# Third phase of the GNN stack: FFN residual and second bias moved from PE accumulation to a PE transpose plus VectorE adds, with ScalarE, VectorE and PE steps reordered

A Trainium2 kernel in raw Bass, reviewed for correctness before it was run.

## The reference

~~~python
import numpy as np
import jax
import jax.numpy as jnp
def _softmax(x, axis=-1):
    return jax.nn.softmax(x, axis=axis)
def _gelu(x):
    return jax.nn.gelu(x, approximate=True)
def _silu(x):
    return jax.nn.silu(x)
def _sigmoid(x):
    return jax.nn.sigmoid(x)
def _layernorm(x, axis=-1, eps=1e-5):
    m = jnp.mean(x, axis=axis, keepdims=True)
    v = jnp.var(x, axis=axis, keepdims=True)
    return (x - m) / jnp.sqrt(v + eps)
def _scatter_add(tgt, idx, src, axis=0):
    return tgt.at[idx].add(src)
def _segment_sum(src, seg, n):
    return jax.ops.segment_sum(src, seg, n)
kernel_name = 'mk_adj_resnorm_d4_adj_512_6e130a'
def setup_inputs(seed: int = 0):
    np.random.seed(seed)
    _w = jnp.asarray
    def _rec_inputs():
        import jax
        import jax.numpy as jnp
        _gk = jax.random.key(seed)
        x = -0.000929 + 1 * jax.random.normal(jax.random.fold_in(_gk, 1), (128, 64, 512), jnp.float32)
        _a = jax.random.bernoulli(jax.random.fold_in(_gk, 2), 0.125, (64, 64))
        adj = _a.astype(jnp.int32)
        return x, adj
    x, adj = _rec_inputs()
    def _L0_gnn_setup():
        import jax, jax.numpy as jnp
        import numpy as np
        B, K, DIN, DOUT = (32, 64, 512, 512)
        key = jax.random.key(seed)
        k1, k2, k3, k4 = jax.random.split(key, 4)
        x = jax.random.normal(k1, (B, K, DIN), dtype=jnp.float32)
        adj = jax.random.randint(k2, (K, K), 0, 2, dtype=jnp.int32)
        W = jax.random.normal(k3, (DOUT, 2 * DIN), dtype=jnp.float32) * 0.02
        b = jax.random.normal(k4, (DOUT,), dtype=jnp.float32) * 0.02
        return {'x': x, 'adj': adj, 'W': W, 'b': b}
    _L0_gnn_all = _L0_gnn_setup()
    _L0_gnn_in = {k: v for k, v in _L0_gnn_all.items() if k in ('W', 'b', )}
    del _L0_gnn_all
    def _L1_gnn_setup():
        import jax, jax.numpy as jnp
        import numpy as np
        LEAKY_ALPHA = 0.01
        NEG_INF = -1000000000.0
        LN_EPS = 1e-05
        def _gat_heads(x, adj, W, a):
            O = W.shape[-1]
            Wh = jnp.einsum('bnf,hfo->bhno', x, W)
            f1 = jnp.einsum('bhno,ho->bhn', Wh, a[:, :O])
            f2 = jnp.einsum('bhno,ho->bhn', Wh, a[:, O:])
            e = f1[:, :, :, None] + f2[:, :, None, :]
            e = jnp.where(e > 0, e, LEAKY_ALPHA * e)
            e = jnp.where(adj[None, None] > 0, e, NEG_INF)
            attn = jax.nn.softmax(e, axis=-1)
            return jnp.einsum('bhnm,bhmo->bhno', attn, Wh)
        key = jax.random.key(seed)
        ks = jax.random.split(key, 10)
        B, N, F_in, F_hid, H, F_out, D_ff = (8, 2048, 512, 512, 4, 512, 512)
        s = 0.05
        return {'enc_inputs': jax.random.normal(ks[0], (B, N, F_in), jnp.float32), 'adj': jax.random.randint(ks[1], (N, N), 0, 2, jnp.int32), 'W_heads': jax.random.normal(ks[2], (H, F_in, F_hid), jnp.float32) * s, 'a_heads': jax.random.normal(ks[3], (H, 2 * F_hid), jnp.float32) * s, 'W_out': jax.random.normal(ks[4], (H * F_hid, F_out), jnp.float32) * s, 'a_out': jax.random.normal(ks[5], (2 * F_out,), jnp.float32) * s, 'w1': jax.random.normal(ks[6], (F_out, D_ff), jnp.float32) * s, 'b1': jnp.zeros((D_ff,), jnp.float32), 'w2': jax.random.normal(ks[7], (D_ff, F_out), jnp.float32) * s, 'b2': jnp.zeros((F_out,), jnp.float32), 'ln_gamma': jnp.ones((F_out,), jnp.float32), 'ln_beta': jnp.zeros((F_out,), jnp.float32)}
    _L1_gnn_all = _L1_gnn_setup()
    _L1_gnn_in = {k: v for k, v in _L1_gnn_all.items() if k in ('W_heads', 'a_heads', 'W_out', 'a_out', 'w1', 'b1', 'w2', 'b2', 'ln_gamma', 'ln_beta', )}
    del _L1_gnn_all
    def _L2_gnn_setup():
        import jax, jax.numpy as jnp
        import numpy as np
        B, N, D = (8, 2048, 512)
        NEG_SLOPE = 0.2
        key = jax.random.key(seed)
        k1, k2, k3, k4, k5 = jax.random.split(key, 5)
        x = jax.random.normal(k1, (B, N, D), dtype=jnp.float32)
        adj = jax.random.randint(k2, (N, N), 0, 2, dtype=jnp.int32)
        adj = jnp.maximum(adj, jnp.eye(N, dtype=jnp.int32))
        W = jax.random.normal(k3, (D, D), dtype=jnp.float32) * (1.0 / np.sqrt(D))
        a_src = jax.random.normal(k4, (D,), dtype=jnp.float32) * (1.0 / np.sqrt(D))
        a_dst = jax.random.normal(k5, (D,), dtype=jnp.float32) * (1.0 / np.sqrt(D))
        return {'x': x, 'adj': adj, 'W': W, 'a_src': a_src, 'a_dst': a_dst}
    _L2_gnn_all = _L2_gnn_setup()
    _L2_gnn_in = {k: v for k, v in _L2_gnn_all.items() if k in ('W', 'a_src', 'a_dst', )}
    del _L2_gnn_all
    def _L3_gnn_setup():
        import jax, jax.numpy as jnp
        import numpy as np
        B, N, D = (8, 2048, 512)
        NEG_SLOPE = 0.2
        key = jax.random.key(seed)
        k1, k2, k3, k4, k5 = jax.random.split(key, 5)
        x = jax.random.normal(k1, (B, N, D), dtype=jnp.float32)
        adj = jax.random.randint(k2, (N, N), 0, 2, dtype=jnp.int32)
        adj = jnp.maximum(adj, jnp.eye(N, dtype=jnp.int32))
        W = jax.random.normal(k3, (D, D), dtype=jnp.float32) * (1.0 / np.sqrt(D))
        a_src = jax.random.normal(k4, (D,), dtype=jnp.float32) * (1.0 / np.sqrt(D))
        a_dst = jax.random.normal(k5, (D,), dtype=jnp.float32) * (1.0 / np.sqrt(D))
        return {'x': x, 'adj': adj, 'W': W, 'a_src': a_src, 'a_dst': a_dst}
    _L3_gnn_all = _L3_gnn_setup()
    _L3_gnn_in = {k: v for k, v in _L3_gnn_all.items() if k in ('W', 'a_src', 'a_dst', )}
    del _L3_gnn_all
    return {
        "x": x,
        "adj": adj,
        "L0_gnn_W": _L0_gnn_in["W"],
        "L0_gnn_b": _L0_gnn_in["b"],
        "L1_gnn_W_heads": _L1_gnn_in["W_heads"],
        "L1_gnn_a_heads": _L1_gnn_in["a_heads"],
        "L1_gnn_W_out": _L1_gnn_in["W_out"],
        "L1_gnn_a_out": _L1_gnn_in["a_out"],
        "L1_gnn_w1": _L1_gnn_in["w1"],
        "L1_gnn_b1": _L1_gnn_in["b1"],
        "L1_gnn_w2": _L1_gnn_in["w2"],
        "L1_gnn_b2": _L1_gnn_in["b2"],
        "L1_gnn_ln_gamma": _L1_gnn_in["ln_gamma"],
        "L1_gnn_ln_beta": _L1_gnn_in["ln_beta"],
        "L2_gnn_W": _L2_gnn_in["W"],
        "L2_gnn_a_src": _L2_gnn_in["a_src"],
        "L2_gnn_a_dst": _L2_gnn_in["a_dst"],
        "L3_gnn_W": _L3_gnn_in["W"],
        "L3_gnn_a_src": _L3_gnn_in["a_src"],
        "L3_gnn_a_dst": _L3_gnn_in["a_dst"],
    }
def reference(x, adj, L0_gnn_W, L0_gnn_b, L1_gnn_W_heads, L1_gnn_a_heads, L1_gnn_W_out, L1_gnn_a_out, L1_gnn_w1, L1_gnn_b1, L1_gnn_w2, L1_gnn_b2, L1_gnn_ln_gamma, L1_gnn_ln_beta, L2_gnn_W, L2_gnn_a_src, L2_gnn_a_dst, L3_gnn_W, L3_gnn_a_src, L3_gnn_a_dst):
    import jax
    import jax.numpy as jnp
    def _L0_gnn_ref(x, adj, W, b):
        import jax, jax.numpy as jnp
        import numpy as np
        B, K, DIN, DOUT = (32, 64, 512, 512)
        Din = x.shape[-1]
        Wi, Wj = (W[:, :Din], W[:, Din:])
        mi = jnp.einsum('bkd,od->bko', x, Wi)
        mj = jnp.einsum('bkd,od->bko', x, Wj)
        a = adj.astype(x.dtype)
        deg = a.sum(axis=1)
        out = deg[None, :, None] * (mi + b) + jnp.einsum('ij,bjo->bio', a, mj)
        return out
    def _L1_gnn_ref(enc_inputs, adj, W_heads, a_heads, W_out, a_out, w1, b1, w2, b2, ln_gamma, ln_beta):
        import jax, jax.numpy as jnp
        import numpy as np
        LEAKY_ALPHA = 0.01
        NEG_INF = -1000000000.0
        LN_EPS = 1e-05
        def _gat_heads(x, adj, W, a):
            O = W.shape[-1]
            Wh = jnp.einsum('bnf,hfo->bhno', x, W)
            f1 = jnp.einsum('bhno,ho->bhn', Wh, a[:, :O])
            f2 = jnp.einsum('bhno,ho->bhn', Wh, a[:, O:])
            e = f1[:, :, :, None] + f2[:, :, None, :]
            e = jnp.where(e > 0, e, LEAKY_ALPHA * e)
            e = jnp.where(adj[None, None] > 0, e, NEG_INF)
            attn = jax.nn.softmax(e, axis=-1)
            return jnp.einsum('bhnm,bhmo->bhno', attn, Wh)
        B, N, _ = enc_inputs.shape
        h = jax.nn.elu(_gat_heads(enc_inputs, adj, W_heads, a_heads))
        h = jnp.transpose(h, (0, 2, 1, 3)).reshape(B, N, -1)
        out = _gat_heads(h, adj, W_out[None], a_out[None])[:, 0]
        out = jax.nn.elu(out)
        ffn = jnp.maximum(out @ w1 + b1, 0.0) @ w2 + b2
        y = ffn + out
        mu = jnp.mean(y, axis=-1, keepdims=True)
        var = jnp.var(y, axis=-1, keepdims=True)
        return (y - mu) / jnp.sqrt(var + LN_EPS) * ln_gamma + ln_beta
    def _L2_gnn_ref(x, adj, W, a_src, a_dst):
        import jax, jax.numpy as jnp
        import numpy as np
        B, N, D = (8, 2048, 512)
        NEG_SLOPE = 0.2
        Wh = jnp.einsum('bnd,de->bne', x, W)
        e_src = jnp.einsum('bnd,d->bn', Wh, a_src)
        e_dst = jnp.einsum('bnd,d->bn', Wh, a_dst)
        logits = e_src[:, :, None] + e_dst[:, None, :]
        logits = jnp.where(logits >= 0, logits, NEG_SLOPE * logits)
        mask = (adj == 0)[None, :, :]
        logits = jnp.where(mask, -jnp.inf, logits)
        attn = jax.nn.softmax(logits, axis=-1)
        attn = jnp.nan_to_num(attn, nan=0.0)
        out = jnp.einsum('bnm,bmd->bnd', attn, Wh)
        return out
    def _L3_gnn_ref(x, adj, W, a_src, a_dst):
        import jax, jax.numpy as jnp
        import numpy as np
        B, N, D = (8, 2048, 512)
        NEG_SLOPE = 0.2
        Wh = jnp.einsum('bnd,de->bne', x, W)
        e_src = jnp.einsum('bnd,d->bn', Wh, a_src)
        e_dst = jnp.einsum('bnd,d->bn', Wh, a_dst)
        logits = e_src[:, :, None] + e_dst[:, None, :]
        logits = jnp.where(logits >= 0, logits, NEG_SLOPE * logits)
        mask = (adj == 0)[None, :, :]
        logits = jnp.where(mask, -jnp.inf, logits)
        attn = jax.nn.softmax(logits, axis=-1)
        attn = jnp.nan_to_num(attn, nan=0.0)
        out = jnp.einsum('bnm,bmd->bnd', attn, Wh)
        return out
    x = _layernorm(x + _L0_gnn_ref(x, adj, L0_gnn_W, L0_gnn_b), axis=-1)
    x = _layernorm(x + _L1_gnn_ref(x, adj, L1_gnn_W_heads, L1_gnn_a_heads, L1_gnn_W_out, L1_gnn_a_out, L1_gnn_w1, L1_gnn_b1, L1_gnn_w2, L1_gnn_b2, L1_gnn_ln_gamma, L1_gnn_ln_beta), axis=-1)
    x = _layernorm(x + _L2_gnn_ref(x, adj, L2_gnn_W, L2_gnn_a_src, L2_gnn_a_dst), axis=-1)
    x = _layernorm(x + _L3_gnn_ref(x, adj, L3_gnn_W, L3_gnn_a_src, L3_gnn_a_dst), axis=-1)
    return x
_drawn_inputs = setup_inputs
def setup_inputs(seed=0):
    import zlib
    import numpy as np
    out = dict(_drawn_inputs(seed))
    spreads = {'L1_gnn_b1': (0.0, 0.1),
     'L1_gnn_b2': (0.0, 0.1),
     'L1_gnn_ln_gamma': (1.0, 0.2),
     'L1_gnn_ln_beta': (0.0, 0.1)}
    factors = {}
    for name, (base, spread) in spreads.items():
        noise = np.random.default_rng([zlib.crc32(name.encode()), seed]).standard_normal(out[name].shape)
        drawn = base * np.exp(spread * noise) if base else spread * noise
        out[name] = jnp.asarray(drawn.astype(out[name].dtype))
    for name, factor in factors.items():
        out[name] = (out[name] * factor).astype(out[name].dtype)
    return out
~~~

## The kernel before

This version passed the check below.

Parts that the change does not touch are left out, as marked.

~~~python
from contextlib import ExitStack
import concourse.bass as bass
from concourse import mybir
F32 = mybir.dt.float32
F32R = mybir.dt.float32r
I32 = mybir.dt.int32
ALU = mybir.AluOpType
ACT = mybir.ActivationFunctionType
AX_X = mybir.AxisListType.X
P = 128
D = 512
KC = D // P
NODES = 64
HEADS = 4
LN_EPS = 1e-5
SLOPE_L1 = 0.01
SLOPE_L23 = 0.2
MASKED_L1 = -1e9
MASKED_L23 = -3e38
def ge(eng, sem, value):
    if not isinstance(value, int) or value > 0:
        eng.wait_ge(sem, value)
# ... lines 23 to 34 left out
class Attention:
    def __init__(self, nc, ctx, name, heads, slope, scores_psum, turned_psum, mask=None):
        def sb(n, shape, dt=F32):
            return ctx.enter_context(nc.sbuf_tensor(f"{name}_{n}", shape, dt))
        def sem(n):
            return ctx.enter_context(nc.semaphore(f"{name}_{n}"))
# ... lines 41 to 120 left out
    def pool_prob(self, nc, pool, t, gate=None):
# ... lines 122 to 130 left out
        ins.then_inc(self.prob_ready, 1)
    def pe_turn(self, nc, pe, t, ident):
        pe.wait_ge(self.prob_ready, t + 1)
        ge(pe, self.turned_ready, 2 * t)
        for h in range(self.heads):
            ins = nc.tensor.transpose(self.turned_psum[:, h, :],
                                      self.prob[:, h, :, :].rearrange("p g j -> p (g j)"), ident[:])
        ins.then_inc(self.turned_done, 1)
    def act_turned(self, nc, act, t):
        act.wait_ge(self.turned_done, t + 1)
# ... lines 141 to 145 left out
class Norm:
    def __init__(self, nc, ctx, name, shifted=False):
        def sb(n, shape):
            return ctx.enter_context(nc.sbuf_tensor(f"{name}_{n}", shape, F32))
        def sem(n):
            return ctx.enter_context(nc.semaphore(f"{name}_{n}"))
# ... lines 152 to 158 left out
        if shifted:
            self.less = sb("less", [P, 1])
            self.less_ready, self.shift_ready = sem("less_ready"), sem("shift_ready")
    def dve_stats(self, nc, dve, t, x):
        nc.vector.bn_stats(self.stats[:], x).then_inc(self.stats_ready, 1)
    def dve_mean(self, nc, dve, t, used):
        dve.wait_ge(self.stats_ready, t + 1)
        ge(dve, used, t)
        ge(dve, self.shift_ready, t)
        nc.vector.memset(self.pause[:], 0.0)
        nc.vector.bn_aggr(self.mv[:], self.stats[:]).then_inc(self.mv_ready, 1)
    def pool_rstd(self, nc, pool, t, used, consts):
        pool.wait_ge(self.mv_ready, t + 1)
        nc.gpsimd.tensor_tensor(self.veps[:], self.mv[:, 1:2], consts[:, 0:1], ALU.add
                                ).then_inc(self.veps_ready, 1)
# ... lines 174 to 185 left out
def gnn_stack_kernel(nc, x, adj, W0T, b0, Wh, ah, Wo, ao, w1, b1, w2, b2, gamma, beta,
                     W2, a2s, a2d, W3, a3s, a3d, out):
    B, N, _ = x.shape
    T = B * N // P
    x_rows = x.rearrange("b n d -> (b n) d")
    out_rows = out.rearrange("b n d -> (b n) d")
    x1_rows = nc.dram_tensor("x1_scratch", (B * N, D), F32).ap()
    att_rows = nc.dram_tensor("att_scratch", (T * P, D), F32).ap()
# ... lines 194 to 197 left out
    with ExitStack() as top:
        def sb(n, shape, dt=F32):
            return top.enter_context(nc.sbuf_tensor(n, shape, dt))
        def sem(n):
            return top.enter_context(nc.semaphore(n))
        NQ = 2 * HEADS * KC
# ... lines 204 to 212 left out
        big_hi = held.enter_context(nc.sbuf_tensor("big_hi", [P, NQ, D], F32R))
        big_lo = held.enter_context(nc.sbuf_tensor("big_lo", [P, NQ, D], F32R))
        att_stored = sem("att_stored")
        stage_loaded = sem("stage_loaded")
        with ExitStack() as ctx:
            def sb(n, shape, dt=F32):
                return ctx.enter_context(nc.sbuf_tensor(n, shape, dt))
            def sem(n):
                return ctx.enter_context(nc.semaphore(n))
            XR, UN = 4, 4
# ... lines 223 to 238 left out
            mixed = [[ctx.enter_context(nc.psum_tensor(f"mixed{b}{k}", [P, 2, 2 * P], F32)) for k in range(2)]
                     for b in range(2)]
            main = [ctx.enter_context(nc.psum_tensor(f"main{b}", [P, D], F32)) for b in range(2)]
            setup_psum = ctx.enter_context(nc.psum_tensor("setup_psum", [P, P], F32))
# ... lines 243 to 259 left out
            def _(sp):
                for g in range(2):
                    sp.dma_start(adj_i[g * NODES:(g + 1) * NODES, :], adj).then_inc(small_loaded, 16)
                sp.dma_start(db[:], b0.partition_broadcast(P)).then_inc(small_loaded, 16)
                for r in range(XR):
# ... lines 265 to 282 left out
            def _(pool):
                nc.gpsimd.memset(ident[:], 0.0).then_inc(zeros_set, 1)
                nc.gpsimd.memset(i64[:], 0.0).then_inc(zeros_set, 1)
                nc.gpsimd.memset(adj_bd[:], 0.0).then_inc(zeros_set, 1)
                nc.gpsimd.memset(same_graph[:], 0.0).then_inc(zeros_set, 1)
                for k, value in enumerate((LN_EPS, -0.5, -1.0)):
                    nc.gpsimd.memset(norm_consts[:, k:k + 1], value).then_inc(consts_set, 1)
                nc.gpsimd.memset(fill1[:], MASKED_L1).then_inc(consts_set, 1)
                pool.wait_ge(zeros_set, 4)
                for g in range(2):
                    r = slice(g * NODES, (g + 1) * NODES)
                    pool.wait_ge(zeros_set, 4 + g)
                    nc.gpsimd.memset(same_graph[r, r], 1.0).then_inc(consts_set, 1)
                    pool.wait_ge(consts_set, 5 + g)
                    nc.gpsimd.affine_select(out=i64[:], in_=i64[:], compare_op=ALU.not_equal, fill=1.0,
# ... lines 298 to 351 left out
            def _(dve):
# ... lines 353 to 357 left out
                nc.vector.tensor_scalar(mask1[:], adj_f[:], 0.0, None, ALU.is_le).then_inc(setup_step, 1)
                nc.vector.tensor_scalar(bias23[:], adj_f[:], 0.0, MASKED_L23, ALU.is_equal, ALU.mult).then_inc(setup_step, 1)
                nc.vector.tensor_scalar(zero_f[:], adj_f[:], 0.0, None, ALU.is_equal).then_inc(setup_step, 1)
                for g in range(2):
# ... lines 362 to 366 left out
                nc.vector.tensor_scalar(spread[:, P:2 * P], ident[:], deg[:], None, ALU.mult
                                        ).then_inc(spread_ready, 1)
                nc.vector.tensor_scalar(db[:], db[:], deg[:], None, ALU.mult).then_inc(setup_step, 1)
                dve.wait_ge(setup_step, 6)
                nc.vector.tensor_scalar(gate[:], none[:], -1.0, 1.0, ALU.mult, ALU.add).then_inc(setup_step, 1)
                dve.wait_ge(bd_turned, 1)
                nc.vector.tensor_copy(spread[:, 0:P], setup_psum[:]).then_inc(spread_ready, 1)
                for k in range(2):
                    s = slice(k * KC, (k + 1) * KC)
                    dve.wait_ge(w0_hi_ready, k + 1)
                    nc.vector.tensor_tensor(w0[1][:, s, :], w0f[:], w0[0][:, s, :].bitcast(F32),
                                            ALU.subtract).then_inc(w0_lo_ready, 1)
                def mix_lo(t, b):
                    for k in range(2):
                        dve.wait_ge(mix_hi_ready, 2 * t + k + 1)
                        nc.vector.tensor_tensor(mix[b][1][:, 2 * k:2 * k + 2, :], mixed[b][k][:],
                                                mix[b][0][:, 2 * k:2 * k + 2, :].bitcast(F32),
                                                ALU.subtract).then_inc(mix_lo_ready, 1)
                def finish(t, r):
                    dve.wait_ge(loaded[r], 16 * (t // XR) + 16 if isinstance(t, int) else 4 * (t - r) + 16)
                    ge(dve, x1_ready, t)
                    nc.vector.tensor_tensor(z[:], xt[r][:], db[:], ALU.add).then_inc(xb_ready, 1)
                    dve.wait_ge(xb_ready, t + 1)
                    dve.wait_ge(main_done, t + 1)
                    nc.vector.tensor_tensor(z[:], main[r % 2][:], z[:], ALU.add).then_inc(z_ready, 1)
                    dve.wait_ge(z_ready, t + 1)
                    norm.dve_stats(nc, dve, t, z[:])
                    norm.dve_mean(nc, dve, t, x1_ready)
                    dve.wait_ge(norm.rstd_ready, t + 1)
                    ge(dve, x1_out[r % 2], 16 * (t // 2) if isinstance(t, int) else 8 * (t - r) + 16 * (r // 2))
                    nc.vector.tensor_scalar(x1[r % 2][:], z[:], norm.mv[:, 0:1], norm.rstd[:],
                                            ALU.subtract, ALU.mult).then_inc(x1_ready, 1)
                dve.wait_ge(setup_step, 7)
                mix_lo(0, 0)
# ... lines 401 to 413 left out
            def _(pe):
                pe.wait_ge(bd_ready, 2)
                pe.wait_ge(consts_set, 7)
                nc.tensor.transpose(setup_psum[:], adj_bd[:], ident[:]).then_inc(bd_turned, 1)
                pe.wait_ge(spread_ready, 2)
                def mixes(t, r):
                    pe.wait_ge(loaded[r % XR], 16 * (t // XR) + 16 if isinstance(t, int)
                               else 4 * (t - r % XR) + 16)
                    for c in range(KC):
# ... lines 423 to 427 left out
                        if c % 2:
                            ins.then_inc(mixed_done, 1)
                def products(t, r):
                    pe.wait_ge(mix_hi_ready, 2 * t + 2)
# ... lines 432 to 436 left out
                    product(nc, main[r % 2][:], (hi[:, :, :P], lo[:, :, :P]), w0,
                            [(c, KC + c) for c in range(KC)], first=False).then_inc(main_done, 1)
                mixes(0, 0)
                pe.wait_ge(w0_hi_ready, 2)
# ... lines 441 to 456 left out
        with ExitStack() as ctx:
            def sb(n, shape, dt=F32):
                return ctx.enter_context(nc.sbuf_tensor(n, shape, dt))
            def sem(n):
                return ctx.enter_context(nc.semaphore(n))
            def pb(n, shape):
                return ctx.enter_context(nc.psum_tensor(n, shape, F32))
# ... lines 464 to 481 left out
            U_HEAD, U_OUT = [0, 1, 2, 0], 1
            SF, SO, SH, ST = 0, NODES, P, 3 * P
# ... lines 484 to 500 left out
            a_rows = ctx.enter_context(nc.sbuf_tensor("a_rows", [P, 2 * HEADS, D], F32))
# ... lines 502 to 602 left out
            def _(dve):
# ... lines 604 to 616 left out
                nc.vector.tensor_tensor(v_hl[:, :, 2 * HEADS:], v_f[:], v_hl[:, :, 0:2 * HEADS].bitcast(F32),
                                        ALU.subtract).then_inc(v_lo_ready, 1)
                def x_lo(t):
                    dve.wait_ge(xT_hi_ready, t + 1)
# ... lines 621 to 630 left out
                def low(k, h):
                    dve.wait_ge(hT_hi_ready, k + 1)
                    nc.vector.tensor_tensor(hT[h % 2][1][:].rearrange("p c n -> p (c n)"), hv[h % 2][:],
                                            hT[h % 2][0][:].bitcast(F32).rearrange("p c n -> p (c n)"),
                                            ALU.subtract).then_inc(hT_lo_ready, 1)
                def step(n, heads, sums, outs):
                    k = 4 * (n - 1)
# ... lines 638 to 646 left out
                    if outs:
# ... lines 648 to 651 left out
                        nc.vector.tensor_tensor_reduce(
                            out=junk[:], in0=who[:], in1=ao_row[:, 0, :], scale=1.0, scalar=0.0,
                            op0=ALU.mult, op1=ALU.add, accum_out=ao_.f[:, 1:2]).then_inc(fo_part, 1)
                        dve.wait_ge(fo_part, n - 1)
                        nc.vector.tensor_tensor_reduce(
                            out=junk[:], in0=who[:], in1=ao_row[:, 1, :], scale=1.0, scalar=0.0,
                            op0=ALU.mult, op1=ALU.add, accum_out=ao_.f[:, 0:1]).then_inc(ao_.f_ready, 1)
                    if heads:
                        at.dve_before_exp(nc, dve, n, fill1)
# ... lines 661 to 688 left out
            def _(pe):
                def turn_x(t):
                    pe.wait_ge(xin_loaded, 16 * t + 16)
                    ge(pe, at.turned_ready, 2 * (t - 1))
                    for c in range(KC):
                        ins = nc.tensor.transpose(turn[:, c, :], xin[:, c * P:(c + 1) * P], ident[:])
                    ins.then_inc(xT_done, 1)
                def sums_of(m, h):
                    k = 4 * m + h
# ... lines 698 to 702 left out
                    for c in range(KC):
                        ins = nc.tensor.matmul(up[U_HEAD[h]][:, c * P:(c + 1) * P],
                                               wh[:, h, c * P:(c + 1) * P], at.turned[:, h, :],
                                               start=True, stop=True)
                    ins.then_inc(u_done, 1)
                def project(n, h):
                    ge(pe, wh_ready, 4 * n + h - 1)
                    product(nc, whp[h % 2][:], xT, (big_hi, big_lo),
                            [(c, h * KC + c) for c in range(KC)]).then_inc(wh_done, 1)
                def out_part(k, h):
                    pe.wait_ge(hT_lo_ready, k + 1)
                    pe.wait_ge(hT_hi_ready, k + 1)
                    product(nc, wop[:], hT[h % 2], (big_hi, big_lo),
                            [(c, (HEADS + h) * KC + c) for c in range(KC)],
                            first=h == 0, last=h == HEADS - 1).then_inc(wo_done, 1)
                def step(n, heads, sums, outs):
                    k = 4 * (n - 1)
                    if heads:
# ... lines 721 to 724 left out
                        for c in range(KC):
                            nc.tensor.matmul(smallp[:, SF:SF + 4 * HEADS], xT[0][:, c, :], v_hl[:, c, :],
                                             start=c == 0, stop=False)
                            ins = nc.tensor.matmul(smallp[:, SF:SF + 2 * HEADS], xT[1][:, c, :],
                                                   v_hl[:, c, 0:2 * HEADS], start=False, stop=c == KC - 1)
                        ins.then_inc(f_done, 1)
                    for h in range(HEADS):
                        if sums:
# ... lines 733 to 755 left out
                    if outs:
# ... lines 757 to 759 left out
                        for c in range(KC):
                            ins = nc.tensor.matmul(up[U_OUT][:, c * P:(c + 1) * P], who[:, c * P:(c + 1) * P],
                                                   ao_.turned[:, 0, :], start=True, stop=True)
                        ins.then_inc(uo_done, 1)
                    if heads:
                        if not (isinstance(n, int) and n == T - 1):
# ... lines 766 to 776 left out
        with ExitStack() as ctx:
            def sb(n, shape, dt=F32):
                return ctx.enter_context(nc.sbuf_tensor(n, shape, dt))
            def sem(n):
                return ctx.enter_context(nc.semaphore(n))
            def pb(n, shape):
                return ctx.enter_context(nc.psum_tensor(n, shape, F32))
            R = 4
            w_hi = sb("w_hi", [P, 4 * KC, D], F32R)
            w_lo = sb("w_lo", [P, 4 * KC, D], F32R)
            stage = [sb(f"stage{b}", [P, KC, D]) for b in range(2)]
            att = [sb(f"att{b}", [P, D]) for b in range(2)]
            attS = [(sb(f"att_hi{b}", [P, KC, P], F32R), sb(f"att_lo{b}", [P, KC, P], F32R)) for b in range(2)]
            h1 = sb("h1", [P, D])
            h1T = (sb("h1T_hi", [P, KC, P], F32R), sb("h1T_lo", [P, KC, P], F32R))
            x1 = [sb(f"x1r{b}", [P, D]) for b in range(2)]
            x1b = sb("x1b", [P, D])
            ident_r = sb("ident_r", [P, P], F32R)
            ones = sb("ones", [P, P])
            sixty_fourth = sb("sixty_fourth", [P, P], F32R)
            b2_halves = sb("b2_halves", [P, D], F32R)
            y = sb("y", [P, D])
            z1 = sb("z1", [P, D])
            x2 = [sb(f"x2_{r}", [P, D]) for r in range(R)]
            x3 = [sb(f"x3_{b}", [P, D]) for b in range(2)]
            res = sb("res", [P, D])
            b1_row, b2_row, gamma_row, beta_row = (sb("b1_row", [P, D]), sb("b2_row", [P, D]),
                                                   sb("gamma_row", [P, D]), sb("beta_row", [P, D]))
            a_row = sb("a_row", [P, 4, D])
            v_f = sb("v2_f", [P, KC, 4])
# ... lines 807 to 838 left out
            w_hi_ready, w_lo_ready, v_part, rows_loaded = (
                sem("w_hi_ready"), sem("w_lo_ready"), sem("v2_part"), sem("rows_loaded"))
            att_loaded = [sem(f"att_loaded{b}") for b in range(2)]
            x1_loaded = [sem(f"x1_loaded{b}") for b in range(2)]
            att_hi_ready, att_lo_ready, h1_done, h1_ready, h1T_done, h1T_hi_ready, h1T_lo_ready = (
                sem("att_hi_ready"), sem("att_lo_ready"), sem("h1_done"), sem("h1_ready"), sem("h1T_done"),
                sem("h1T_hi_ready"), sem("h1T_lo_ready"))
            y_done, scaled, x1b_ready, z1_ready, x2_ready = (
                sem("y_done"), sem("scaled"), sem("x1b_ready"), sem("z1_ready"), sem("x2_ready"))
            ident_r_ready, b2_ready, ones_ready = sem("ident_r_ready"), sem("b2_ready"), sem("ones_ready")
            res_stored = sem("res_stored")
            block = ctx.enter_context(nc.Block())
            def run(eng, step, ahead=0):
                stop = T // R - (1 if ahead else 0)
                for n in range(2 * R):
                    step(n, n % R)
                with eng.Fori(2, stop) as g:
                    n = g * R
                    for r in range(R):
# ... lines 858 to 860 left out
            def live(n, lag):
                return not isinstance(n, int) or 0 <= n - lag < T
            def pair(t, r):
                return 16 * (t // 2 + 1) if isinstance(t, int) else 8 * (t - r % 2) + 16
            @block.sync
            def _(sp):
                for k, w in enumerate(weights):
                    ge(sp, w_lo_ready, k - 1)
                    sp.dma_start(stage[k % 2][:], chunked(w)).then_inc(w_loaded[k % 2], 16)
                    if k < 2:
                        sp.dma_start(att[k][:], rows(att_rows, k)).then_inc(att_loaded[k], 16)
                        sp.dma_start(x1[k][:], rows(x1_rows, k)).then_inc(x1_loaded[k], 16)
                    if k == 0:
                        for row, src in ((b1_row, b1), (b2_row, b2), (gamma_row, gamma), (beta_row, beta)):
                            sp.dma_start(row[:], src.partition_broadcast(P)).then_inc(rows_loaded, 16)
                        for j, src in enumerate((a2d, a2s, a3d, a3s)):
                            sp.dma_start(a_row[:, j, :], src.partition_broadcast(P)).then_inc(rows_loaded, 16)
                def step(n, r):
                    if live(n, 4):
                        sp.wait_ge(g3.x_ready, n - 3)
                        sp.dma_start(rows(out_rows, n - 4), res[:]).then_inc(res_stored, 16)
                    if live(n, 0) and live(n, -2):
                        sp.wait_ge(att_lo_ready, n + 1)
                        sp.dma_start(att[r % 2][:], rows(att_rows, n + 2)).then_inc(att_loaded[r % 2], 16)
                        sp.wait_ge(x1b_ready, n + 1)
                        sp.dma_start(x1[r % 2][:], rows(x1_rows, n + 2)).then_inc(x1_loaded[r % 2], 16)
                run(sp, step, ahead=2)
                sp.wait_ge(res_stored, 16 * T)
            @block.gpsimd
            def _(pool):
                nc.gpsimd.memset(ones[:], 1.0).then_inc(ones_ready, 1)
                nc.gpsimd.memset(sixty_fourth[:].bitcast(F32), 1.0 / NODES).then_inc(ones_ready, 1)
                g2.att.pool_zero(nc)
                g3.att.pool_zero(nc)
                def att_lo(t, r):
                    pool.wait_ge(att_hi_ready, t + 1)
                    nc.gpsimd.tensor_tensor(attS[r % 2][1][:].rearrange("p c n -> p (c n)"), att[r % 2][:],
                                            attS[r % 2][0][:].bitcast(F32).rearrange("p c n -> p (c n)"),
                                            ALU.subtract).then_inc(att_lo_ready, 1)
                def terms(g, t, k, x, ready):
                    if isinstance(t, int) and t == 0:
# ... lines 902 to 912 left out
                def step(n, r):
# ... lines 914 to 934 left out
                    if live(n, 0):
                        if isinstance(n, int) and n == 0:
                            pool.wait_ge(rows_loaded, 128)
                        pool.wait_ge(x1_loaded[r % 2], pair(n, r))
                        ge(pool, z1_ready, n)
                        nc.gpsimd.tensor_tensor(x1b[:], x1[r % 2][:], beta_row[:], ALU.add
                                                ).then_inc(x1b_ready, 1)
                    if live(n, 1):
                        diag(g2, n - 1)
                    if live(n, 3):
                        g3.att.pool_prob(nc, pool, n - 3, gate)
                att_lo(0, 0)
                run(pool, step, ahead=1)
            @block.scalar
            def _(act):
                def att_hi(t, r):
                    act.wait_ge(att_loaded[r % 2], pair(t, r))
                    ge(act, y_done, t - 1)
                    nc.scalar.copy(attS[r % 2][0][:].rearrange("p c n -> p (c n)"), att[r % 2][:]
                                   ).then_inc(att_hi_ready, 1)
                def x_hi(g, t):
                    act.wait_ge(g.xT_done, t + 1)
                    ge(act, g.wh_done, t)
                    nc.scalar.copy(g.xT[0][:], g.turn[:]).then_inc(g.xT_hi_ready, 1)
                def wh_out(g, t):
                    act.wait_ge(g.wh_done, t + 1)
                    ge(act, g.sums_done, t)
                    nc.scalar.copy(g.wh[:], bank_a[:]).then_inc(g.wh_ready, 1)
                def turned(g, t):
                    ge(act, g.sums_done, t)
                    g.att.act_turned(nc, act, t)
                def dots(g, t):
                    ge(act, g.att.summed, t)
                    ge(act, g.att.diag_ready, t)
                    for k in range(2):
                        act.wait_ge(g.terms_ready, 2 * t + k + 1)
                        nc.scalar.activation(g.terms[:, k, :], g.terms[:, k, :], ACT.Identity,
                                             accum_out=g.att.f[:, k:k + 1]).then_inc(g.att.f_ready, 1)
                def normalise(norm, t, z, x, ready):
                    act.wait_ge(norm.shift_ready, t + 1)
                    nc.scalar.activation(x, z, ACT.Identity, scale=norm.rstd[:], bias=norm.shift[:]
                                         ).then_inc(ready, 1)
                def step(n, r):
# ... lines 978 to 993 left out
                    if live(n, 0):
                        act.wait_ge(h1T_done, n + 1)
                        ge(act, y_done, n)
                        nc.scalar.activation(h1T[0][:], turn_h[:], ACT.Relu).then_inc(h1T_hi_ready, 1)
                    if live(n, 3):
                        dots(g3, n - 3)
                    if live(n, 1):
                        x_hi(g2, n - 1)
                    if live(n, 3):
                        wh_out(g3, n - 3)
                    if live(n, 4):
                        ge(act, res_stored, 16 * (n - 4))
                        normalise(g3.norm, n - 4, g3.z[:], res[:], g3.x_ready)
                    if live(n, 1):
                        dots(g2, n - 1)
                    if live(n, 3):
                        g3.att.act_exp(nc, act, n - 3)
                    if live(n, 2):
                        turned(g2, n - 2)
                for k in range(4):
                    act.wait_ge(w_loaded[k % 2], 16 * (k // 2 + 1))
                    nc.scalar.copy(w_hi[:, k * KC:(k + 1) * KC, :], stage[k % 2][:]
                                   ).then_inc(w_hi_ready, 1)
                    if k == 0:
                        att_hi(0, 0)
                for g in (g2, g3):
                    for k in range(2):
                        act.wait_ge(g.v_spread, k + 1)
                        nc.scalar.copy(g.v_row[:, k, :], g.sums[:]).then_inc(g.v_ready, 1)
                run(act, step, ahead=1)
            @block.vector
            def _(dve):
                for k in range(4):
                    dve.wait_ge(w_hi_ready, k + 1)
                    nc.vector.tensor_tensor(w_lo[:, k * KC:(k + 1) * KC, :], stage[k % 2][:],
                                            w_hi[:, k * KC:(k + 1) * KC, :].bitcast(F32),
                                            ALU.subtract).then_inc(w_lo_ready, 1)
                    if k == 0:
                        dve.wait_ge(rows_loaded, 128)
                        nc.vector.tensor_copy(ident_r[:], ident[:]).then_inc(ident_r_ready, 1)
                        nc.vector.tensor_copy(b2_halves[:], b2_row[:]).then_inc(ident_r_ready, 1)
                        dve.wait_ge(ident_r_ready, 2)
                        nc.vector.tensor_tensor(b2_halves[NODES:, :], b2_row[NODES:, :],
                                                b2_halves[NODES:, :].bitcast(F32), ALU.subtract
                                                ).then_inc(b2_ready, 1)
                    if k < 2:
                        continue
                    g = (g2, g3)[k - 2]
                    for c in range(KC):
                        for s in range(2):
                            j = 2 * KC * (k - 2) + 2 * c + s
                            ge(dve, v_part, j)
                            nc.vector.tensor_tensor_reduce(
                                out=scrap[:], in0=stage[k % 2][:, c, :], in1=a_row[:, 2 * (k - 2) + s, :],
# ... lines 1048 to 1061 left out
                def scores(g, t):
# ... lines 1063 to 1065 left out
                    nc.vector.scalar_tensor_tensor(a.e1[:, 0, :], a.scores_psum, a.f[:, 1:2], bias23[:],
                                                   ALU.add, ALU.add).then_inc(a.summed, 1)
                def leaky(g, t):
                    a = g.att
# ... lines 1070 to 1077 left out
                def residual(g, t, x):
                    dve.wait_ge(g.sums_done, t + 1)
                    ge(dve, g.x_ready, t)
                    nc.vector.tensor_tensor(g.z[:], g.sums[:], x, ALU.add).then_inc(g.z_ready, 1)
                def stats(g, t):
                    dve.wait_ge(g.z_ready, t + 1)
                    g.norm.dve_stats(nc, dve, t, g.z[:])
                def step(n, r):
                    if live(n, 1):
                        dve.wait_ge(y_done, n)
                        n_y.dve_stats(nc, dve, n - 1, bank_b[:])
                    if live(n, 3):
                        residual(g2, n - 3, x2[(r - 3) % R][:])
                    if live(n, 1):
                        n_y.dve_mean(nc, dve, n - 1, scaled)
                    if live(n, 3):
                        stats(g2, n - 3)
                    if live(n, 1):
                        dve.wait_ge(n_y.mv_ready, n)
                        ge(dve, z1_ready, n - 1)
                        nc.vector.scalar_tensor_tensor(y[:], bank_b[:], n_y.mv[:, 0:1], gamma_row[:],
                                                       ALU.subtract, ALU.mult).then_inc(scaled, 1)
                    if live(n, 3):
                        g2.norm.dve_mean(nc, dve, n - 3, g2.x_ready)
                    if live(n, 1):
                        dve.wait_ge(scaled, n)
                        dve.wait_ge(n_y.rstd_ready, n)
                        dve.wait_ge(x1b_ready, n)
                        ge(dve, x2_ready, n - 1)
                        nc.vector.scalar_tensor_tensor(z1[:], y[:], n_y.rstd[:], x1b[:], ALU.mult, ALU.add
                                                       ).then_inc(z1_ready, 1)
                    if live(n, 2):
                        scores(g2, n - 2)
                    if live(n, 1):
                        dve.wait_ge(z1_ready, n)
                        n_1.dve_stats(nc, dve, n - 1, z1[:])
                    if live(n, 2):
                        leaky(g2, n - 2)
                    if live(n, 1):
                        n_1.dve_mean(nc, dve, n - 1, x2_ready)
                    if live(n, 2):
                        peak(g2, n - 2)
                    if live(n, 2):
                        g2.att.dve_after_exp(nc, dve, n - 2, gate)
                    if live(n, 0):
                        dve.wait_ge(h1_done, n + 1)
                        ge(dve, h1T_done, n)
                        nc.vector.tensor_tensor(h1[:], bank_b[:], b1_row[:], ALU.add).then_inc(h1_ready, 1)
                    if live(n, 3):
                        x_lo(g3, n - 3)
                    if live(n, 4):
                        residual(g3, n - 4, x3[r % 2][:])
                    if live(n, 0):
                        dve.wait_ge(h1T_hi_ready, n + 1)
                        nc.vector.scalar_tensor_tensor(h1T[1][:], turn_h[:], 0.0, h1T[0][:].bitcast(F32),
                                                       ALU.max, ALU.subtract).then_inc(h1T_lo_ready, 1)
                    if live(n, 4):
                        stats(g3, n - 4)
# ... lines 1136 to 1147 left out
            def _(pe):
                def turn_x(g, t, x, ready):
                    pe.wait_ge(ready, t + 1)
                    ge(pe, g.xT_lo_ready, t)
                    for c in range(KC):
                        ins = nc.tensor.transpose(g.turn[:, c, :], x[:, c * P:(c + 1) * P], ident[:])
                    ins.then_inc(g.xT_done, 1)
                def project(g, t):
                    pe.wait_ge(g.xT_lo_ready, t + 1)
# ... lines 1157 to 1172 left out
                def step(n, r):
# ... lines 1174 to 1177 left out
                    if live(n, 2):
                        ge(pe, g3.wh_ready, n - 3)
                        project(g2, n - 2)
                        if live(n, 4):
                            pe.wait_ge(g3.att.turned_ready, 2 * (n - 3))
                        elif live(n, 3):
                            pe.wait_ge(g2.att.turned_ready, 2 * (n - 2))
                        spread(g2, n - 2)
                    if live(n, 0):
                        pe.wait_ge(att_lo_ready, n + 1)
                        ge(pe, scaled, n)
                        product(nc, bank_b[:], attS[r % 2], (w_hi, w_lo), [(c, c) for c in range(KC)]
                                ).then_inc(h1_done, 1)
                    if live(n, 3):
                        turn_x(g3, n - 3, x3[(r - 3) % 2], g2.x_ready)
                    if live(n, 4):
                        sums(g3, n - 4)
                    if live(n, 0):
                        pe.wait_ge(h1_ready, n + 1)
                        ge(pe, h1T_lo_ready, n)
                        for c in range(KC):
                            ins = nc.tensor.transpose(turn_h[:, c, :], h1[:, c * P:(c + 1) * P], ident[:])
                        ins.then_inc(h1T_done, 1)
                    if live(n, 1):
                        turn_x(g2, n - 1, x2[(r - 1) % R], x2_ready)
                    if live(n, 3):
                        ge(pe, g2.wh_ready, capped(n - 1, T))
                        project(g3, n - 3)
                        if live(n, 2):
                            pe.wait_ge(g2.att.summed, n - 1)
                        elif live(n, 4):
                            pe.wait_ge(g3.att.turned_ready, 2 * (n - 3))
                        spread(g3, n - 3)
                    if live(n, 0):
                        if isinstance(n, int) and n == 0:
                            pe.wait_ge(ident_r_ready, 2)
                            pe.wait_ge(b2_ready, 1)
                            pe.wait_ge(ones_ready, 2)
                        pe.wait_ge(h1T_lo_ready, n + 1)
                        product(nc, bank_b[:], h1T, (w_hi, w_lo), [(c, KC + c) for c in range(KC)], last=False)
                    if live(n, 2):
                        if live(n, 3):
                            pe.wait_ge(g3.att.summed, n - 2)
                        g2.att.pe_turn(nc, pe, n - 2, ident)
                    if live(n, 0):
                        nc.tensor.matmul(bank_b[:], sixty_fourth[:], b2_halves[:], start=False, stop=False)
                        for c in range(KC):
                            for k in range(2):
                                ins = nc.tensor.matmul(bank_b[:, c * P:(c + 1) * P], attS[r % 2][k][:, c, :],
                                                       ident_r[:], start=False, stop=c == KC - 1 and k == 1)
                        ins.then_inc(y_done, 1)
                    if live(n, 2):
                        sums(g2, n - 2)
                def vectors(g):
                    pe.wait_ge(ones_ready, 1)
                    for s in range(2):
                        pe.wait_ge(g.diag_v_ready, s + 1)
                        ge(pe, g.v_ready, s)
                        nc.tensor.matmul(g.sums[:], ones[:], diag_v[s][:].rearrange("p c n -> p (c n)"),
                                         start=True, stop=True).then_inc(g.v_spread, 1)
# ... lines 1238 to 1241 left out
_INS = ['x', 'adj', 'L0_gnn_W', 'L0_gnn_b', 'L1_gnn_W_heads', 'L1_gnn_a_heads', 'L1_gnn_W_out', 'L1_gnn_a_out',
        'L1_gnn_w1', 'L1_gnn_b1', 'L1_gnn_w2', 'L1_gnn_b2', 'L1_gnn_ln_gamma', 'L1_gnn_ln_beta',
        'L2_gnn_W', 'L2_gnn_a_src', 'L2_gnn_a_dst', 'L3_gnn_W', 'L3_gnn_a_src', 'L3_gnn_a_dst']
def kernel(**inputs):
# ... lines 1246 to 1251 left out
    for name in _INS:
# ... lines 1253 to 1257 left out
        args.append(nc.dram_tensor(f"in_{name}", a.shape, _mybir.dt.from_np(a.dtype), kind="ExternalInput").ap())
    shape = inputs['x'].shape
    out = nc.dram_tensor("out_0", shape, _mybir.dt.float32, kind="ExternalOutput").ap()
# ... lines 1261 to 1264 left out
~~~

## The change

The FFN output bank used to receive `b2` and the residual `att` through extra matmuls (`sixty_fourth`/`b2_halves`, and hi and lo halves against `ident_r`). Now PE transposes `att` once into `turn_h`, and VectorE forms `att_b2 = turn_h + b2_row` and then `y = bank_b + att_b2`. This drops nine accumulating matmuls per tile and frees `bank_b` as soon as `y` exists. The second FFN product is split around `pe_turn`, and ScalarE runs the softmax-critical work before `dots(g2)` and the final normalise.

~~~diff
--- before.py
+++ after.py
@@ -790,12 +790,10 @@
             h1 = sb("h1", [P, D])
             h1T = (sb("h1T_hi", [P, KC, P], F32R), sb("h1T_lo", [P, KC, P], F32R))
             x1 = [sb(f"x1r{b}", [P, D]) for b in range(2)]
             x1b = sb("x1b", [P, D])
-            ident_r = sb("ident_r", [P, P], F32R)
             ones = sb("ones", [P, P])
-            sixty_fourth = sb("sixty_fourth", [P, P], F32R)
-            b2_halves = sb("b2_halves", [P, D], F32R)
+            att_b2 = sb("att_b2", [P, D])
             y = sb("y", [P, D])
             z1 = sb("z1", [P, D])
             x2 = [sb(f"x2_{r}", [P, D]) for r in range(R)]
             x3 = [sb(f"x3_{b}", [P, D]) for b in range(2)]
@@ -844,9 +842,10 @@
                 sem("att_hi_ready"), sem("att_lo_ready"), sem("h1_done"), sem("h1_ready"), sem("h1T_done"),
                 sem("h1T_hi_ready"), sem("h1T_lo_ready"))
             y_done, scaled, x1b_ready, z1_ready, x2_ready = (
                 sem("y_done"), sem("scaled"), sem("x1b_ready"), sem("z1_ready"), sem("x2_ready"))
-            ident_r_ready, b2_ready, ones_ready = sem("ident_r_ready"), sem("b2_ready"), sem("ones_ready")
+            att_turned, att_b2_ready, y_ready, ones_ready = (
+                sem("att_turned"), sem("att_b2_ready"), sem("y_ready"), sem("ones_ready"))
             res_stored = sem("res_stored")
             block = ctx.enter_context(nc.Block())
             def run(eng, step, ahead=0):
                 stop = T // R - (1 if ahead else 0)
@@ -880,17 +879,17 @@
                         sp.wait_ge(g3.x_ready, n - 3)
                         sp.dma_start(rows(out_rows, n - 4), res[:]).then_inc(res_stored, 16)
                     if live(n, 0) and live(n, -2):
                         sp.wait_ge(att_lo_ready, n + 1)
+                        sp.wait_ge(att_turned, n + 1)
                         sp.dma_start(att[r % 2][:], rows(att_rows, n + 2)).then_inc(att_loaded[r % 2], 16)
                         sp.wait_ge(x1b_ready, n + 1)
                         sp.dma_start(x1[r % 2][:], rows(x1_rows, n + 2)).then_inc(x1_loaded[r % 2], 16)
                 run(sp, step, ahead=2)
                 sp.wait_ge(res_stored, 16 * T)
             @block.gpsimd
             def _(pool):
                 nc.gpsimd.memset(ones[:], 1.0).then_inc(ones_ready, 1)
-                nc.gpsimd.memset(sixty_fourth[:].bitcast(F32), 1.0 / NODES).then_inc(ones_ready, 1)
                 g2.att.pool_zero(nc)
                 g3.att.pool_zero(nc)
                 def att_lo(t, r):
                     pool.wait_ge(att_hi_ready, t + 1)
@@ -948,9 +947,9 @@
             @block.scalar
             def _(act):
                 def att_hi(t, r):
                     act.wait_ge(att_loaded[r % 2], pair(t, r))
-                    ge(act, y_done, t - 1)
+                    ge(act, h1_done, t - 1)
                     nc.scalar.copy(attS[r % 2][0][:].rearrange("p c n -> p (c n)"), att[r % 2][:]
                                    ).then_inc(att_hi_ready, 1)
                 def x_hi(g, t):
                     act.wait_ge(g.xT_done, t + 1)
@@ -1000,17 +999,17 @@
                     if live(n, 1):
                         x_hi(g2, n - 1)
                     if live(n, 3):
                         wh_out(g3, n - 3)
+                    if live(n, 3):
+                        g3.att.act_exp(nc, act, n - 3)
+                    if live(n, 2):
+                        turned(g2, n - 2)
+                    if live(n, 1):
+                        dots(g2, n - 1)
                     if live(n, 4):
                         ge(act, res_stored, 16 * (n - 4))
                         normalise(g3.norm, n - 4, g3.z[:], res[:], g3.x_ready)
-                    if live(n, 1):
-                        dots(g2, n - 1)
-                    if live(n, 3):
-                        g3.att.act_exp(nc, act, n - 3)
-                    if live(n, 2):
-                        turned(g2, n - 2)
                 for k in range(4):
                     act.wait_ge(w_loaded[k % 2], 16 * (k // 2 + 1))
                     nc.scalar.copy(w_hi[:, k * KC:(k + 1) * KC, :], stage[k % 2][:]
                                    ).then_inc(w_hi_ready, 1)
@@ -1029,14 +1028,8 @@
                                             w_hi[:, k * KC:(k + 1) * KC, :].bitcast(F32),
                                             ALU.subtract).then_inc(w_lo_ready, 1)
                     if k == 0:
                         dve.wait_ge(rows_loaded, 128)
-                        nc.vector.tensor_copy(ident_r[:], ident[:]).then_inc(ident_r_ready, 1)
-                        nc.vector.tensor_copy(b2_halves[:], b2_row[:]).then_inc(ident_r_ready, 1)
-                        dve.wait_ge(ident_r_ready, 2)
-                        nc.vector.tensor_tensor(b2_halves[NODES:, :], b2_row[NODES:, :],
-                                                b2_halves[NODES:, :].bitcast(F32), ALU.subtract
-                                                ).then_inc(b2_ready, 1)
                     if k < 2:
                         continue
                     g = (g2, g3)[k - 2]
                     for c in range(KC):
@@ -1084,22 +1077,26 @@
                     g.norm.dve_stats(nc, dve, t, g.z[:])
                 def step(n, r):
                     if live(n, 1):
                         dve.wait_ge(y_done, n)
-                        n_y.dve_stats(nc, dve, n - 1, bank_b[:])
+                        ge(dve, z1_ready, n - 1)
+                        dve.wait_ge(att_b2_ready, n)
+                        nc.vector.tensor_tensor(y[:], bank_b[:], att_b2[:], ALU.add).then_inc(y_ready, 1)
                     if live(n, 3):
                         residual(g2, n - 3, x2[(r - 3) % R][:])
                     if live(n, 1):
+                        dve.wait_ge(y_ready, n)
+                        n_y.dve_stats(nc, dve, n - 1, y[:])
+                    if live(n, 3):
+                        stats(g2, n - 3)
+                    if live(n, 1):
                         n_y.dve_mean(nc, dve, n - 1, scaled)
                     if live(n, 3):
-                        stats(g2, n - 3)
+                        g2.norm.dve_mean(nc, dve, n - 3, g2.x_ready)
                     if live(n, 1):
                         dve.wait_ge(n_y.mv_ready, n)
-                        ge(dve, z1_ready, n - 1)
-                        nc.vector.scalar_tensor_tensor(y[:], bank_b[:], n_y.mv[:, 0:1], gamma_row[:],
+                        nc.vector.scalar_tensor_tensor(y[:], y[:], n_y.mv[:, 0:1], gamma_row[:],
                                                        ALU.subtract, ALU.mult).then_inc(scaled, 1)
-                    if live(n, 3):
-                        g2.norm.dve_mean(nc, dve, n - 3, g2.x_ready)
                     if live(n, 1):
                         dve.wait_ge(scaled, n)
                         dve.wait_ge(n_y.rstd_ready, n)
                         dve.wait_ge(x1b_ready, n)
@@ -1116,8 +1113,13 @@
                     if live(n, 1):
                         n_1.dve_mean(nc, dve, n - 1, x2_ready)
                     if live(n, 2):
                         peak(g2, n - 2)
+                    if live(n, 0):
+                        dve.wait_ge(att_turned, n + 1)
+                        ge(dve, y_ready, n)
+                        nc.vector.tensor_tensor(att_b2[:], turn_h[:].rearrange("p c n -> p (c n)"), b2_row[:],
+                                                ALU.add).then_inc(att_b2_ready, 1)
                     if live(n, 2):
                         g2.att.dve_after_exp(nc, dve, n - 2, gate)
                     if live(n, 0):
                         dve.wait_ge(h1_done, n + 1)
@@ -1183,19 +1185,24 @@
                         elif live(n, 3):
                             pe.wait_ge(g2.att.turned_ready, 2 * (n - 2))
                         spread(g2, n - 2)
                     if live(n, 0):
+                        pe.wait_ge(att_loaded[r % 2], pair(n, r))
+                        ge(pe, h1T_lo_ready, n)
+                        for c in range(KC):
+                            ins = nc.tensor.transpose(turn_h[:, c, :], att[r % 2][:, c * P:(c + 1) * P], ident[:])
+                        ins.then_inc(att_turned, 1)
                         pe.wait_ge(att_lo_ready, n + 1)
-                        ge(pe, scaled, n)
+                        ge(pe, y_ready, n)
                         product(nc, bank_b[:], attS[r % 2], (w_hi, w_lo), [(c, c) for c in range(KC)]
                                 ).then_inc(h1_done, 1)
                     if live(n, 3):
                         turn_x(g3, n - 3, x3[(r - 3) % 2], g2.x_ready)
                     if live(n, 4):
                         sums(g3, n - 4)
                     if live(n, 0):
                         pe.wait_ge(h1_ready, n + 1)
-                        ge(pe, h1T_lo_ready, n)
+                        pe.wait_ge(att_b2_ready, n + 1)
                         for c in range(KC):
                             ins = nc.tensor.transpose(turn_h[:, c, :], h1[:, c * P:(c + 1) * P], ident[:])
                         ins.then_inc(h1T_done, 1)
                     if live(n, 1):
@@ -1208,25 +1215,17 @@
                         elif live(n, 4):
                             pe.wait_ge(g3.att.turned_ready, 2 * (n - 3))
                         spread(g3, n - 3)
                     if live(n, 0):
-                        if isinstance(n, int) and n == 0:
-                            pe.wait_ge(ident_r_ready, 2)
-                            pe.wait_ge(b2_ready, 1)
-                            pe.wait_ge(ones_ready, 2)
                         pe.wait_ge(h1T_lo_ready, n + 1)
-                        product(nc, bank_b[:], h1T, (w_hi, w_lo), [(c, KC + c) for c in range(KC)], last=False)
+                        product(nc, bank_b[:], h1T, (w_hi, w_lo), [(c, KC + c) for c in range(2)], last=False)
                     if live(n, 2):
                         if live(n, 3):
                             pe.wait_ge(g3.att.summed, n - 2)
                         g2.att.pe_turn(nc, pe, n - 2, ident)
                     if live(n, 0):
-                        nc.tensor.matmul(bank_b[:], sixty_fourth[:], b2_halves[:], start=False, stop=False)
-                        for c in range(KC):
-                            for k in range(2):
-                                ins = nc.tensor.matmul(bank_b[:, c * P:(c + 1) * P], attS[r % 2][k][:, c, :],
-                                                       ident_r[:], start=False, stop=c == KC - 1 and k == 1)
-                        ins.then_inc(y_done, 1)
+                        product(nc, bank_b[:], h1T, (w_hi, w_lo), [(c, KC + c) for c in range(2, KC)], first=False
+                                ).then_inc(y_done, 1)
                     if live(n, 2):
                         sums(g2, n - 2)
                 def vectors(g):
                     pe.wait_ge(ones_ready, 1)
~~~

## The check

The check is the build for the chip, then a run in the instruction-level simulator with its race detector on. The run must end, and the outputs must be finite and agree with the reference within bounds. The ways it can end:

A. it passes
B. a data race: two accesses to the same memory (SBUF, PSUM or DRAM) that nothing orders, a PSUM bank conflict among them
C. a semaphore race: a wait that different increments can meet, or an increment or clear that is not ordered with a wait and can change what the wait sees
D. deadlock or hang: instructions wait on each other for ever, whether the build finds the cycle, the simulator stops, or the run times out
E. NaN or inf turns up in an output or on the way
F. wrong values: finite, but they differ from the reference by more than the check allows
G. a read of memory that was never written or still holds another tile's data, or an access out of bounds
H. the build refuses the kernel: no space, an operand or instruction that the hardware rules do not allow, or a check of the builder such as low-precision accumulation
I. the chip stops the program with an error

## The review, before the run

**`turn_h`, now used twice per tile.**
- The att transpose waits `ge(pe, h1T_lo_ready, n)`. The `h1T_lo` op itself waits `h1T_hi_ready`, so both readers of tile n-1 are done.
- VectorE reads after `att_turned, n + 1`.
- The h1 transposes wait `att_b2_ready, n + 1`, then ScalarE waits `h1T_done`.
- PE, VectorE and ScalarE are therefore never in this bank unordered.

**`bank_b`.**
- The h1 product of tile n opens the bank after `ge(pe, y_ready, n)`, and the only VectorE read of the y sum is now the add that increments `y_ready`.
- The second product follows `h1_ready` and `h1T_lo_ready`.
- Its halves cover c = 0,1 with `last=False` and c = 2,3 with `first=False`. There is one start, and `y_done` sits on the last matmul. `pe_turn` interrupted the accumulation before as well.
- `h1T` is rewritten only after `ge(act, y_done, n)`, which covers the second half.

**`y` and `att_b2`, single buffers.**
- In step n, `y` for tile n-1 is written after `z1_ready >= n-1`, so `z1` of tile n-2 has read it.
- bn_stats waits `y_ready, n`. The in-place scale waits `mv_ready, n`, which follows stats through bn_aggr. Input and output overlap exactly.
- `att_b2` of tile n is written after `y_ready >= n` and read in step n+1 after `att_b2_ready >= n+1`.

**`att` and `attS`.**
- SP reloads `att[r % 2]` after `att_lo_ready` and the new `att_turned, n + 1`, so PE's read is covered.
- PE's wait `pair(n, r)` gives 16, 16, 32, 32 for n = 0..3. In the loop it is `8*(n - r%2) + 16`, the same value. The next DMA on that semaphore is issued only after PE has passed the wait.
- `attS` is now read only by the h1 product. `ge(act, h1_done, t - 1)` covers tile t-2, the same slot.

**Counts.** `att_turned`, `att_b2_ready` and `y_ready` each have one producer and one increment per tile, 64 in all. Step T waits for 64. `ones_ready` now reaches 1, and the visible wait is 1. `rows_loaded` 128 is still awaited on VectorE before `b2_row` is used.

**Deadlock, the place of least trust.**
- VectorE blocks on `att_turned` before `dve_after_exp(g2)`. PE reaches that transpose after `spread(g2, n-2)`. It needs only `h1T_lo` of step n-1 and a load that SP issued in step n-2. No cycle.
- ScalarE now runs `act_exp(g3)` and `turned(g2)` before `dots(g2)` and `normalise(g3)`. `turned(g2, n-2)` needs `pe_turn`, which needs `prob_ready`, `h1T_lo_ready` and `g3.att.summed`.
- Pool's `diag(g2, n-1)` would block without `dots`, but only x1b precedes it and only `pool_prob(g3, n-3)` follows it in the shown tail. `pool_prob(g2, n-2)` must lie in the earlier omitted part.
- `spread(g2, n-1)` and `residual(g3, n-3)`, which use the delayed results, belong to step n+1.
- SP's out-store waits for the later normalise, but the loads behind it feed step n+1 at the earliest.

**Layout and numerics.** The removed matmul `attS[:, c, :]` against the identity gave the same block as transposing `att[:, c*P:(c+1)*P]`. The fp32 transpose with `ident` is the form h1 already uses. Bias and residual are now added in fp32, so accuracy should not fall.

**Operand rules and space.** Each new VectorE add takes one PSUM and one SBUF input; the PSUM page of the Trainium skill allows at most one PSUM tensor. SBUF use falls. Semaphores rise by one net. No shown code still names `ident_r`, `sixty_fourth` or `b2_halves`.

The remaining risk is in omitted lines: a hidden order that relied on the stricter `scaled` or `y_done` waits, or a reference to a removed name.

A 86%, B 4%, C 1%, D 5%, E 0.5%, F 1.5%, G 0.5%, H 1%, I 0.5%

Forecast: A

## The result

The version passed the check.

## Which parts matter

Each of these was run through the same check:

- the change without its part at lines 1096 to 1188 (from `dve.wait_ge(n_y.mv_ready, n)`) of the kernel before: deadlocked ("DeadlockException: Deadlock detected! / simulate(): machine quiescent with 44 timeline(s) still parked — deadlock: /   core 0 I-3113: parked on SemWait { wait: SyncWait { sync_type: semaphore, id: 186, ant_name: Some("att_turned"), wait_mode: sem_ge_imm, wait_value: Some(1), wait_reg: None }, receive_overhead_ns: 0 }")

## Why

The pass and one run with a part left out are the evidence. The rest is read from the code, and each slip below is marked where it was not run.

**`att_turned`, the part the run decides.** Every use of this semaphore is in the diff. In code order they are:
- SP's `sp.wait_ge(att_turned, n + 1)`;
- VectorE's `dve.wait_ge(att_turned, n + 1)`;
- PE's `ins.then_inc(att_turned, 1)`, after four transposes.

The left-out part, lines 1096 to 1188, holds the VectorE wait and the PE increment. The SP wait stayed in, and nothing was left to raise the semaphore. The simulator reported a timeline parked on `att_turned` with `wait_value: Some(1)`, which is `n + 1` at n = 0. SP's wait is the only one left that fits. The message prints one of 44 parked timelines. The kept PE and VectorE waits on `att_b2_ready` had also lost their increment, and the kept increment of `y_ready` stands behind the VectorE one.

**Why the full version does not close a cycle there.** SP's wait at step n comes before its load of tile n + 2. Of SP's loads, PE's transpose of tile n needs only tile n, loaded up front for tiles 0 and 1 and in SP's step n - 2 afterwards. On VectorE the wait stands after `scores(g2, n - 2)`. On PE the transposes stand after `spread(g2, n - 2)`. The two engines therefore meet in the same order.

**`turn_h`.** It now holds the turned `att` and then the turned `h1`.
- PE enters after `ge(pe, h1T_lo_ready, n)`, which follows ScalarE's read through `h1T_hi_ready`.
- The second fill waits `pe.wait_ge(att_b2_ready, n + 1)`.

With only the old waits there, the order against VectorE's add of `b2_row` would have rested on `h1_ready`, whose own add comes later in VectorE's program order; the new wait names the reader directly (not run without it).

**`bank_b`.** The wait before the next tile's product went from `scaled` to `y_ready`. That is enough because statistics and scaling now read `y`, so the add is the last reader of the finished sum. Had bn_stats still read `bank_b`, `y_ready` would have been too early (not run). The second product is cut into c = 0, 1 with `last=False` and c = 2, 3 with `first=False`. On a chip, leaving out `first=False` would have restarted the sum and lost half of it (not run).

**`y` and `att_b2`.** Both are single buffers.
- `ge(dve, z1_ready, n - 1)` now stands before the add, because the add is the first write of `y`.
- The in-place scale follows `mv_ready`, which comes after bn_stats.
- `ge(dve, y_ready, n)` keeps `att_b2` until the previous add has read it.

**`att` and `attS`.** `att` gained a reader, so SP gained a wait. `attS` lost its late reader, so `ge(act, h1_done, t - 1)` can replace `y_done`: it covers tile t - 2, the last user of the slot.

**Values.** The old matmul summed 64 rows of rounded `b2_row` and 64 rows of its remainder, each times 1/64, which gives `b2` up to rounding. The new add gives it directly. Transposed blocks of `att` match the old products with the identity, up to the rounding of the hi and lo halves.

**Not settled.** The left-out run removed several edits at once, so it does not show that each wait is needed. The ScalarE reordering depends partly on lines not printed; only the pass shows that it ends. No run timed the change.

## On a chip

The check lists a PSUM bank conflict among its failures and ended without one, but that is the simulator's finding and not the chip's. It matters where PE fills `turn_h` or `bank_b` and VectorE or ScalarE reads the same tensor: the Trainium skill's PSUM page says that two engines in one bank and quadrant at once raise an error and can give wrong data. Nothing shown covers a run on a chip, its exact results or its speed.

## The review in hindsight

The forecast was right. What decided it was tracing each new semaphore from its one producer to its waits and checking the two loosened waits against the remaining readers. The step that `ge(pe, y_ready, n)` suffices because "the only VectorE read of the y sum is now the add that increments `y_ready`" is sound. The step that `attS` "is now read only by the h1 product" leaves out Pool's `att_lo`, which reads the hi half; its conclusion holds, because the product waits for `att_lo_ready`.

The deadlock section has a thin spot. It followed VectorE's wait on `att_turned` and ScalarE's new order, but not SP's new wait, which the review named only for the reuse of `att`. SP runs its steps in order, so that wait also holds back the `x1` load behind it and the next output store. The run with a part left out parked at a wait on `att_turned`, and SP's is the only one remaining there.

The printed code points to no cycle there: the transposes of tile n need a load that SP issued two steps earlier, or up front. The review had that fact in "a load that SP issued in step n-2" but did not join it to SP's wait.

On Pool, the review said that `pool_prob(g2, n-2)` "must lie in the earlier omitted part". That was an inference, and it kept a share for D.

## What to carry to other kernels

When a change adds a semaphore, list its increments and all its waits, including those on the DMA-issuing engine; in the run above, waits kept without their increment stopped the kernel. When a buffer gains a reader, add that reader's completion to whatever refills the buffer. When a wait is loosened, name every remaining reader, on each engine, and check that the new semaphore rises only after all of them have finished.
